# A change to a kernel

A Trainium2 kernel in raw Bass. Each change is traced through the code before it is run; then its result is given, and at the end why.

## The inputs

From the reference program:

~~~python
kernel_name = 'mk_early_fusion_d1_tok_img768_r4_b605f3'
~~~

The reference program's inputs, by name, type and shape:

~~~text
x: float32 [32, 3, 96, 96]
txt: float32 [32, 128, 192]
L0_tok_ln_gamma: float32 [3840]
L0_tok_ln_beta: float32 [3840]
L0_tok_W: float32 [192, 3840]
L0_tok_b: float32 [192]
L0_attn_w_key: float32 [512, 192]
L0_attn_w_value: float32 [512, 192]
L0_attn_w_query: float32 [512, 192]
L0_attn_w_gate: float32 [8, 192]
L0_attn_w_out: float32 [192, 512]
L0_ffn_norm_w: float32 [192]
L0_ffn_router_w: float32 [8, 192]
L0_ffn_gate_w: float32 [8, 384, 192]
L0_ffn_up_w: float32 [8, 384, 192]
L0_ffn_down_w: float32 [8, 192, 384]
~~~

## The kernel

This version passes the check below. Parts that the changes do not touch are left out, as marked.

~~~python
import itertools
from contextlib import ExitStack
import concourse.bass as bass
from concourse import mybir
ALU = mybir.AluOpType
ACT = mybir.ActivationFunctionType
AX = mybir.AxisListType
F32 = mybir.dt.float32
F32R = mybir.dt.float32r
BF16 = mybir.dt.bfloat16
I32 = mybir.dt.int32
U32 = mybir.dt.uint32
P = 128
B = 32
D = 192
# ... lines 16 to 21 left out
SEQ = 164
TQ = 4
TILES = SEQ // TQ
PTILES = NPATCH // TQ
# ... lines 26 to 28 left out
CT_TILES = CHUNK // TQ
CHUNKS = -(-SEQ // CHUNK)
# ... lines 31 to 33 left out
NE = 8
DE = 384
FC = DE // P
REGION = TILES * P + P
SLOTS = TILES * 2 + NE - 1
TAB = SLOTS + 2
D1 = P
D2 = D - P
LN_EPS = 1e-5
RMS_EPS = 1e-6
DECAY = 0.95
WRITE = 0.1
C_KEY, C_TOK = 0, CHUNKS
C_MASK = C_TOK + TILES
C_STAT = C_MASK + CHUNK
C_EXP = C_STAT + 24
# ... lines 50 to 56 stand in the diff
C_ALL = C_ONE + 2
WCOLS = 30
# ... lines 59 to 67 stand in the diff
UNITS = DOWN_UNITS + 3 * NE
RING = 3
LN_GROUPS = ((9, 17), (17, 25), (25, 33), (33, 41), (0, 9))
XBUF = 3
TURNS = 2 * CHUNKS
class Steps:
    def __init__(self, eng, sem):
        self.eng, self.sem, self.base, self.n = eng, sem, 0, 0
    def mark(self, ins):
        self.n += 1
        return ins.then_inc(self.sem, 1)
    def wait(self):
        self.eng.wait_ge(self.sem, self.base + self.n)
    def wait_apart(self):
        self.wait()
        self.eng.nop(nofuse=True)
    def link(self, ins):
        self.mark(ins)
        self.wait()
def build(nc, pixels, bands, text, W, bias, attn_w, par, norm_w, router_w, gu_w, down_w, consts, out):
    with ExitStack() as ctx:
# ... lines 89 to 91 left out
        def at(name, shape, dt, offset):
            return nc.alloc_sbuf_tensor_at(name, shape, dt, offset=offset)
# ... lines 94 to 98 left out
        def sb(name, shape, dt=F32):
            n = 4 if dt != BF16 else 2
            for s in shape[1:]:
                n *= s
            return at(name, shape, dt, room(n))
        def sem(name):
            return ctx.enter_context(nc.semaphore(name))
        r_w = room(NE * 3 * 2 * DE * 4 + NE * FC * 2 * D * 4)
# ... lines 107 to 122 left out
        r_wd = r_w + NE * 3 * 2 * DE * 4
        wa = at("wa", [P, NE * 3 * 2 * DE], F32R, r_w)
        wa5 = wa[:].rearrange("p (e r w f) -> p e r w f", e=NE, r=3, w=2)
        wd = at("wd", [P, NE * FC * 2 * D], F32R, r_wd)
        wd4 = wd[:].rearrange("p (g h d) -> p g h d", h=2, d=D)
        ring = [at(f"ring{i}", [P, DE], F32, r_gh + 18688 + 1536 * i) for i in range(RING)]
        wcT = at("wcT", [P, 24, 193], F32, r_kv)
        rw8 = at("rw8", [NE, D], F32, r_kv + 18560)
        nw8 = at("nw8", [NE, D], F32, r_kv + 19328)
        biasr = at("biasr", [1, D], F32, r_kv + 20096)
        rowsb = at("rowsb", [2, 2, D], F32, r_kv + 20864)
        keysT = at("keysT", [DH, 2, CHUNKS, P], F32, r_kv)
        valsT = at("valsT", [DH, 2, CHUNKS, P], F32, r_kv + 2 * CHUNKS * P * 4)
        hres = at("hres", [P, TILES * D], F32, r_hres)
        sm = at("sm", [P, 512], F32, r_gh + 4096)
        arow = [at(f"arow{i}", [P, D], F32, r_gh + 6144 + 768 * i) for i in range(2)]
        crow = [at(f"crow{i}", [P, XC], F32, r_gh + 7680 + 800 * i) for i in range(2)]
        xfd = [at(f"xf{p}", [P, CT_TILES, DROW], F32, r_gh + 9280 + 3136 * p) for p in range(XBUF)]
        r_ffn = r_kv
        xh = [at(f"xh{i}", [P, 2 * P], F32R, r_ffn + 1024 * i) for i in range(2)]
        xl = [at(f"xl{i}", [P, 2 * P], F32R, r_ffn + 2048 + 1024 * i) for i in range(2)]
        sg = [at(f"sg{i}", [P, DE], F32, r_ffn + 4096 + 1536 * i) for i in range(2)]
        hh = [at(f"hh{i}", [P, DE], F32, r_ffn + 7168 + 1536 * i) for i in range(2)]
        hth = [at(f"hth{i}", [P, DE], F32R, r_ffn + 10240 + 1536 * i) for i in range(2)]
# ... lines 147 to 153 stand in the diff
        slotf = sb("slotf", [P, 3, TAB])
# ... lines 155 to 163 stand in the diff
        ident = sb("ident", [P, P])
        ltri = sb("ltri", [P, P], BF16)
        onesb = sb("onesb", [P, P], BF16)
        scb = sb("scb", [P, 2, D])
# ... lines 168 to 173 left out
        selr = sb("selr", [P, 2, PTILES, TQ])
# ... lines 175 to 185 left out
        mvt = sb("mvt", [P, TILES, 2])
        lt = sb("lt", [P, 6, TILES])
        std1, rstd1, den1, a1, b1, aD = (lt[:, k, :] for k in range(6))
        stats2 = sb("stats2", [P, 4, 6])
        mv2 = sb("mv2", [P, 4, 2])
        sq = sb("sq", [P, 2, 4])
        rs = sb("rs", [P, CHUNKS, 2, 4])
        bb = sb("bb", [P, CHUNKS, 2, 4])
# ... lines 194 to 200 stand in the diff
        r_xT0 = room(4096)
        xT = [at("xT0", [DH, 2, 512], F32, r_xT0), at("xT1", [DH, 2, 512], F32, r_gh)]
        tmp = [at(f"tmp{i}", [P, D], F32, r_xT0 + 2048 + 768 * i) for i in range(2)]
        zrow = sb("zrow", [P, DROW])
        oh = sb("oh", [P, 64])
        ohm = sb("ohm", [P, 64])
        eb = sb("eb", [P, NE, 5], BF16)
        ecs = sb("ecs", [P, NE, 5], BF16)
# ... lines 209 to 217 stand in the diff
        bank.append(ctx.enter_context(nc.psum_tensor("bank7", [P, 512], F32)))
        pair4 = pair[:].rearrange("p (k w) -> p k w", k=2)[:, :, 0:2 * AC].rearrange("p k (j w) -> p k j w", j=2)
        RK = 2 * AC
# ... lines 221 to 248 left out
        s_v2, s_sd2, s_s2, s_xf = sem("var2"), sem("std2"), sem("rstd2"), sem("xf_ready")
        s_e, s_pf, s_pos, s_upd = (sem(n) for n in ("onehots", "prefix_mm", "positions", "residual_ready"))
        s_scat = [[sem(f"scattered{p}_{j}") for j in range(4)] for p in range(XBUF)]
        s_hi, s_lo, s_cnt = sem("expert_high"), sem("expert_low"), sem("counts_ready")
        s_cread, s_tab, s_zf = sem("counts_mm"), sem("table"), sem("tail_zeroed")
        s_xs = [sem(f"xs_in{i}") for i in range(2)]
        s_ys = [sem(f"y_stored{i}") for i in range(2)]
        s_xst, s_xh, s_xlo, s_gu, s_sg, s_hh = (sem(n) for n in (
            "xsT_mm", "xsT_high", "xsT_low", "gate_up_mm", "silu", "hidden"))
# ... lines 258 to 268 stand in the diff
            return NH // 2 * (h % 2) + h // 2
        def wcol(dr):
            return 6 * (dr + 1) + (0, 0, 3, 6)[dr + 1]
        def pipeline(eng, step, parts, ahead, peel=0):
            first, last = -max(ahead), SLOTS - 1 - min(ahead)
            lo = -min(ahead) + (-min(ahead)) % 2 + peel
            n = (SLOTS - max(ahead) - lo) // 2
            def there(k):
                return "".join(p for p, a in zip(parts, ahead) if 0 <= k + a < SLOTS)
            for k in range(first, lo):
                step(k, k % 2, there(k))
            with eng.Fori(0, n) as i:
# ... lines 281 to 284 left out
        def nt(c):
            return min(CT_TILES, TILES - CT_TILES * c)
        def scattered(c):
            return 32 * (c // XBUF)
# ... lines 289 to 307 stand in the diff
                sp.dma_start(wraw[:, 15 * i:15 * i + 15, :], W[:, 15 * i:15 * i + 15, :]).then_inc(s_wraw[i], 16)
            for i in range(2):
                sp.dma_start(imgT[:, 2 * i:2 * i + 2], pixels[:, 2 * i:2 * i + 2]).then_inc(s_img[i], 16)
            for i in range(2):
                sp.dma_start(band[i][:], bands[:, i]).then_inc(s_band[i], 16)
            sp.dma_start(imgT[:, 4:6], pixels[:, 4:6]).then_inc(s_img[2], 16)
            sp.dma_start(hres3[:, PTILES:TILES, :], text).then_inc(s_txt, 16)
            sp.wait_ge(s_wprep, 1)
            sp.wait_ge(s_row, 1)
            for q in range(TQ):
                sp.dma_start(x0[32 * q:32 * q + 32, :], text[32 * q]).then_inc(s_x0, 16)
            sp.dma_start(imgT[:, 6:8], pixels[:, 6:8]).then_inc(s_img[3], 16)
            sp.dma_start(aw[:], attn_w).then_inc(s_attw, 16)
            for i in range(2):
                sp.wait_ge(s_sq, 12 + 9 * i)
                sp.dma_start(band[i][:], bands[:, 2 + i]).then_inc(s_band[2 + i], 16)
            sp.wait_ge(s_sq, 30)
            sp.wait_ge(s_pat, PTILES)
            sp.dma_start(wd4[:, :, 1, :].bitcast(F32), down_w).then_inc(s_rawd, 16)
# ... lines 327 to 342 stand in the diff
                for j in range(4):
                    n = len([c for c in range(p, CHUNKS, XBUF) if 4 * c + j < TILES])
                    sp.wait_ge(s_scat[p][j], 32 * n)
# ... lines 346 to 355 stand in the diff
                for b in range(2):
                    load_slot(2 * i + 2 + b, b)
            if SLOTS % 2:
# ... lines 359 to 369 stand in the diff
            act.dma_start(qpar[:], par).then_inc(s_par, 16)
            act.dma_start(cst[:], consts).then_inc(s_cst, 16)
            act.dma_start(biasr[:], bias).then_inc(s_bias, 16)
# ... lines 373 to 375 left out
            def square(out, src, k):
                nc.scalar.activation(out, src, ACT.Square, accum_out=sc[:, k // 12, k % 12:k % 12 + 1]).then_inc(s_sq, 1)
                act.wait_ge(s_sq, next(square_n))
# ... lines 379 to 391 left out
            def std_text(g):
                a, b = LN_GROUPS[g]
                act.wait_ge(s_v1, g + 1)
                nc.scalar.activation(std1[:, a:b], mvt[:, a:b, 1], ACT.Sqrt, bias=cst[:, C_EPS:C_EPS + 1]).then_inc(s_sd1, 1)
            def add_norm(g):
                act.wait_ge(s_r1, g + 1)
                for t in range(*LN_GROUPS[g]):
                    nc.scalar.activation(hres3[:, t, :], hres3[:, t, :], ACT.Identity, scale=a1[:, t:t + 1],
                                         bias=b1[:, t:t + 1]).then_inc(s_h1, 1)
            for p in range(9):
# ... lines 402 to 404 left out
                nc.scalar.activation(sd2[:, p:p + 1], sd2[:, 16 + p:17 + p], ACT.Sqrt).then_inc(s_psd, 1)
# ... lines 406 to 409 left out
                if p == 5:
                    act.wait_ge(s_v0, 1)
                    nc.scalar.activation(sx[:, 0:1], mv0[:, 1:2], ACT.Sqrt, bias=cst[:, C_EPS:C_EPS + 1]).then_inc(s_sd0, 1)
# ... lines 413 to 430 left out
            nc.scalar.copy(k0T[:, :, 0:HEAD_S], bank[4][:, 0:4 * HEAD_S].rearrange("p (k s) -> p k s", k=4)).then_inc(s_k0head, 1)
            act.wait_ge(s_gs, 1)
            nc.scalar.activation(kgate[:], gsum[:], ACT.Sigmoid).then_inc(s_g8out, 1)
            def xT_out(c, half):
# ... lines 435 to 437 left out
                w = P * min(2, nt(c) - 2 * half)
                nc.scalar.copy(xT[c % 2][:, :, 256 * half:256 * half + w],
                               bank[1][0:DH, :].rearrange("p (m s) -> p m s", m=2)[:, :, 0:w]).then_inc(s_xT, 1)
            for g in range(2):
                act.wait_ge(s_kv, 2 * NH + NH + g - 1)
                nc.scalar.copy(keysT[:, :, 0:3, 64 * g:64 * g + 64],
# ... lines 444 to 446 left out
            def rows(c):
# ... lines 448 to 450 left out
                nc.scalar.activation(crow[c % 2][:], bank[7][:, D:D + XC], ACT.Copy,
                                     scale=kgate[:, c:c + 1]).then_inc(s_rows, 1)
                nc.scalar.copy(arow[c % 2][:], bank[7][:, 0:D]).then_inc(s_rows, 1)
            def state_out(c):
                act.wait_ge(s_nu, c)
                nc.scalar.copy(nst[c % 2][:, :, 0:XC], bank[4][0:DH, 0:2 * XC].rearrange("p (m d) -> p m d", m=2)
                               ).then_inc(s_ns, 1)
# ... lines 458 to 474 stand in the diff
                                         scale=rs[:, c, 1, j:j + 1], bias=bb[:, c, 1, j:j + 1]).then_inc(s_xf, 1)
            def add_norm2(c):
                for j in range(nt(c)):
                    t = hres3[:, 4 * c + j, :]
                    nc.scalar.activation(t, t, ACT.Identity, scale=a2[:, c, j:j + 1],
                                         bias=bb[:, c, 0, j:j + 1]).then_inc(s_upd, 1)
            def high(n):
                if unit(n) is None:
# ... lines 483 to 485 left out
                    ins = nc.scalar.copy(wd4[:, g, 0, :], wd4[:, g, 1, :].bitcast(F32))
                else:
                    e, k = unit(n)
                    if k == 0:
                        act.wait_ge(s_rawm[e], 16)
                        ins = nc.scalar.activation(wa5[:, e, 0], wa5[:, e, 1].bitcast(F32), ACT.Copy, scale=nwab[:, 0:1])
                    else:
                        r = 2 * e + k - 1
                        act.wait_ge(s_rawr[r % RING], 32 * (r // RING + 1))
                        ins = nc.scalar.activation(wa5[:, e, 2, k - 1], ring[r % RING][:], ACT.Copy, scale=nwab[:, 1:2])
                ins.then_inc(s_hi, 1)
            act.wait_ge(s_kgr, 1)
# ... lines 498 to 503 stand in the diff
                    high(n)
                if c + 1 < CHUNKS and nt(c + 1) > 2:
                    xT_out(c + 1, 1)
# ... lines 507 to 510 left out
                for n in turn_units(2 * c + 1):
                    high(n)
                if c + 2 < CHUNKS:
                    rows(c + 2)
# ... lines 515 to 520 stand in the diff
                if "x" in parts:
                    act.wait_ge(s_xst, k + 3)
                    nc.scalar.copy(xh[b][:], bank[5][:, 0:2 * P]).then_inc(s_xh, 1)
# ... lines 524 to 526 left out
                if "h" in parts:
                    act.wait_ge(s_ht, k + 1)
                    nc.scalar.copy(hth[b][:], bank[4][:, 0:DE]).then_inc(s_hth, 1)
                if "t" in parts:
                    o = 1 - b
# ... lines 532 to 546 stand in the diff
            pool.memset(ident[:], 0.0).then_inc(s_pool, 1)
            pool.memset(onesb[:], 1.0).then_inc(s_pool, 1)
            pool.memset(ltri[:], 1.0).then_inc(s_pool, 1)
            pool.wait_ge(s_pool, 4)
            pool.affine_select(out=ident[:], in_=ident[:], compare_op=ALU.not_equal, fill=1.0, base=0,
                               pattern=[[-1, P]], channel_multiplier=1)
            pool.affine_select(out=ltri[:], in_=ltri[:], compare_op=ALU.is_gt, fill=0.0, base=0,
                               pattern=[[1, P]], channel_multiplier=-1).then_inc(s_cons, 1)
            def scatter(c):
# ... lines 556 to 561 stand in the diff
                            ap=posu[c % XBUF][:, 2 * j + k:2 * j + k + 1], axis=0), xfd[c % XBUF][:, j, :], None
                            ).then_inc(s_scat[c % XBUF][j], 16)
            for c in range(CHUNKS):
# ... lines 565 to 576 stand in the diff
                store(SLOTS - 1, 0)
        @block.tensor
        def _(pe):
# ... lines 580 to 586 left out
            pe.matmul(bank[4][0:2, 0:D], cst[0:1, C_ONE:C_ONE + 2], biasr[:], start=False, stop=True).then_inc(s_row, 1)
# ... lines 588 to 701 left out
            def scores(c):
                w = P * nt(c)
                pe.wait_ge(s_xT, 2 * c + (nt(c) + 1) // 2)
# ... lines 705 to 716 left out
            def ranks(c):
# ... lines 718 to 720 left out
                pe.matmul(o, onesb[:], ecs[:, :, 0:nt(c)], start=False, stop=True).then_inc(s_pf, 1)
# ... lines 722 to 780 left out
            def step(k, b, parts="xght"):
                if "x" in parts:
                    pe.wait_ge(s_xs[b], 16 * (k - b + 4))
# ... lines 784 to 826 left out
        def _(v):
# ... lines 828 to 831 left out
            for dr in range(-1, 3):
# ... lines 833 to 835 left out
                st.mark(v.tensor_tensor(wcT[:, k:k + 6, 0:D], wraw[:, w:w + 6, :],
                                        gb[:, w:w + 6, 0].unsqueeze(2).to_broadcast([P, 6, D]), ALU.mult))
                if dr in (0, 1):
                    st.wait()
                    for s in range(2):
                        a = 64 * (1 - s)
                        for c in range(CH):
                            dst = wcT[a:a + 64, k + 3 * s + c, 0:D]
                            st.mark(v.scalar_tensor_tensor(out=dst, in0=wraw[a:a + 64, w + 6 + c, :],
                                                           scalar=gb[a:a + 64, w + 6 + c, 0:1], in1=dst,
                                                           op0=ALU.mult, op1=ALU.add))
            st.wait()
            v.memset(zrow[:], 0.0).then_inc(s_wprep, 1)
# ... lines 849 to 851 left out
            v.tensor_tensor(rowsb[:], bank[4][0:2, 0:D].unsqueeze(1).to_broadcast([2, 2, D]),
                            ident[0:2, 0:2].unsqueeze(2).to_broadcast([2, 2, D]), ALU.mult).then_inc(s_rowm, 1)
            v.wait_ge(s_rw8, 32)
            st.link(v.tensor_tensor(rw8[:], rw8[:], nw8[:], ALU.mult))
            st.link(v.tensor_reduce(rwm[:], rw8[:], AX.X, ALU.add))
            st.link(v.tensor_scalar(rwm[:], rwm[:], 1.0 / D, None, ALU.mult))
            v.tensor_scalar(rw8[:], rw8[:], rwm[:], None, ALU.subtract).then_inc(s_router, 1)
# ... lines 859 to 866 stand in the diff
            st.mark(v.memset(ecs[:], 0.0))
            v.memset(x0T[:], 0.0).then_inc(s_zpad, 1)
            st.wait()
            v.wait_ge(s_spread, 2)
            st.mark(v.tensor_copy(scb[:].rearrange("p k d -> p (k d)"), bank[4][:, 0:2 * D]))
            router = bank[7][0:DH, 0:2 * NE].rearrange("p (m e) -> p m e", m=2)
# ... lines 873 to 879 stand in the diff
                mean, var, q, rs = (sd2[:, 25 + k:26 + k] for k in range(4))
                v.wait_ge(s_pat, p + 1)
                v.wait_ge(s_sq, 4 * min(p + 1, 3) + 3 * max(0, p - 2))
                st.mark(v.tensor_scalar(mean, acc[:, D:D + 1], -1.0 / PFEAT, None, ALU.mult))
                st.link(v.tensor_reduce(var, sc[:, j, 3 * i + 1:3 * i + 5], AX.X, ALU.add))
                st.link(v.tensor_tensor(q, mean, mean, ALU.mult))
                st.link(v.tensor_scalar(var, var, 1.0 / PFEAT, LN_EPS, ALU.mult, ALU.add))
                v.tensor_tensor(sd2[:, 16 + p:17 + p], var, q, ALU.subtract).then_inc(s_pv, 1)
                t = tmp[p % 2]
                v.scalar_tensor_tensor(out=t[:], in0=sumwb, scalar=mean, in1=acc[:, 0:D],
                                       op0=ALU.mult, op1=ALU.add).then_inc(s_patout, 1)
                v.wait_ge(s_patout, p + 1)
                v.wait_ge(s_psd, p + 1)
                st.link(v.reciprocal(rs, sd2[:, p:p + 1]))
                for q4 in range(4):
                    tt = GRID * (3 * (q4 // 2) + i) + 3 * (q4 % 2) + j
                    a, o = 32 * q4, 32 * (tt % TQ)
                    ins = v.scalar_tensor_tensor(out=hres3[o:o + 32, tt // TQ, :], in0=t[a:a + 32, :],
                                                 scalar=rs[a:a + 32, :], in1=constb[a:a + 32, :],
                                                 op0=ALU.mult, op1=ALU.add)
                ins.then_inc(s_ptok, 1)
            def bn1(tiles, at):
# ... lines 902 to 912 left out
            def scale1(g):
                a, b = LN_GROUPS[g]
                v.wait_ge(s_sd1, g + 1)
                st.wait()
# ... lines 917 to 919 left out
                v.scalar_tensor_tensor(out=b1[:, a:b], in0=mvt[:, a:b, 0], scalar=-1.0, in1=rstd1[:, a:b],
                                       op0=ALU.mult, op1=ALU.mult).then_inc(s_r1, 1)
                st.link(v.reciprocal(den1[:, a:b], den1[:, a:b]))
                st.mark(v.tensor_tensor(aD[:, a:b], den1[:, a:b], cst[:, C_TOK + a:C_TOK + b], ALU.mult))
            for p in range(9):
# ... lines 925 to 929 left out
                if p == 4:
# ... lines 931 to 937 left out
                    v.tensor_tensor(wq, wq, wqm[:].unsqueeze(2).to_broadcast([P, 4, D]), ALU.subtract).then_inc(s_wqc, 1)
                if p == 5:
# ... lines 940 to 942 left out
                    v.tensor_scalar(x0n[:], x0[:], mv0[:, 0:1], sx[:, 2:3], ALU.subtract, ALU.mult).then_inc(s_x0n, 1)
                    v.wait_ge(s_ptok, 6)
                    st.mark(bn1(EARLY, 0))
                if p == 7:
                    v.wait_ge(s_x0t, 1)
                    v.wait_ge(s_zpad, 1)
                    v.tensor_copy(x0T[:, :, NPATCH:SEQ].rearrange("p m (n q) -> p m q n", q=TQ),
                                  bank[2][0:DH, 0:2 * P].rearrange("p (m q n) -> p m q n", m=2, q=TQ)).then_inc(s_x0T, 1)
            v.wait_ge(s_ptok, PTILES)
            st.wait()
# ... lines 953 to 957 left out
            v.tensor_tensor(selr[:, 1], sel, b1[:, 0:PTILES].unsqueeze(2).to_broadcast([P, PTILES, TQ]), ALU.mult).then_inc(s_rsel, 1)
# ... lines 959 to 970 left out
            v.tensor_reduce(gsum[:], gpick[:], AX.X, ALU.add).then_inc(s_gs, 1)
# ... lines 972 to 976 left out
            v.tensor_tensor(kgate[:], kgate[:], cst[:, C_KEY:C_KEY + CHUNKS], ALU.mult).then_inc(s_kgr, 1)
# ... lines 978 to 983 left out
            st.wait()
            def mask(c):
                w = P * nt(c)
                v.wait_ge(s_sc, c + 1)
                v.tensor_tensor(sm[:, 0:w].rearrange("p (t b) -> p t b", b=B),
                                bank[0][:, 0:w].rearrange("p (t b) -> p t b", b=B),
                                cst[:, C_MASK:C_MASK + TQ * nt(c)].unsqueeze(2).to_broadcast([P, TQ * nt(c), B]),
                                ALU.mult).then_inc(s_sm, 1)
            def residual(c):
                for j in range(nt(c)):
# ... lines 994 to 996 left out
                    v.scalar_tensor_tensor(out=hres3[:, n, :], in0=pair4[:, j // 2, j % 2, 0:D], scalar=aD[:, n:n + 1],
                                           in1=hres3[:, n, :], op0=ALU.mult, op1=ALU.add).then_inc(s_h2, 1)
            def sums(c):
                a, b = -(-nt(c) // 2), min(2, nt(c))
                zz = z[:, 0:nt(c), :].rearrange("p (k j) e -> p k j e", k=a)
                st.link(v.tensor_tensor(zz, pair4[:, 0:a, 0:b, D:XC],
                                        aD[:, 4 * c:4 * c + nt(c)].rearrange("p (k j) -> p k j", k=a).unsqueeze(3)
                                        .to_broadcast([P, a, b, NE]), ALU.mult))
                v.tensor_tensor(zz, pair4[:, 0:a, 0:b, XC:AC], zz, ALU.add).then_inc(s_z, 1)
            def stats_2(c):
                v.wait_ge(s_h2, 4 * c + nt(c))
                for j in range(nt(c)):
                    st.mark(v.bn_stats(stats2[:, j, :], hres3[:, 4 * c + j, :]))
                st.wait_apart()
                for j in range(nt(c)):
                    ins = v.bn_aggr(mv2[:, j, :], stats2[:, j, :])
                ins.then_inc(s_v2, 1)
            def picks(c):
                n = nt(c)
                v.wait_ge(s_z, c + 1)
# ... lines 1017 to 1023 stand in the diff
                for j in range(n):
                    st.mark(v.max_index(i8[:, j, :], t8[:, j, :], z[:, j, :]))
                st.wait()
# ... lines 1027 to 1029 left out
                st.link(v.tensor_tensor(ohv.rearrange("p (a e) -> p a e", e=NE),
                                        cst[:, C_EXP:C_EXP + NE].unsqueeze(1).to_broadcast([P, 2 * n, NE]),
                                        fi.unsqueeze(2).to_broadcast([P, 2 * n, NE]), ALU.is_equal))
                o4 = ohv.rearrange("p (j k e) -> p j k e", k=2, e=NE)
                st.link(v.tensor_tensor(eb[:, :, 1:1 + n].rearrange("p e j -> p j e"), o4[:, :, 0, :], o4[:, :, 1, :], ALU.add))
                v.tensor_tensor_scan(ecs[:].rearrange("p e j -> p (e j)"), smask[:].rearrange("p e j -> p (e j)"),
                                     eb[:].rearrange("p e j -> p (e j)"), 0.0, ALU.mult, ALU.add).then_inc(s_e, 1)
                v.wait_ge(s_e, c + 1)
            def places(c):
                n, x = nt(c), c % XBUF
# ... lines 1040 to 1042 left out
                st.link(v.tensor_tensor(ohm[:, 0:16 * n].rearrange("p (j k e) -> p j k e", k=2, e=NE),
                                        oh[:, 0:16 * n].rearrange("p (j k e) -> p j k e", k=2, e=NE),
                                        bank[6][:, RK:RK + NE * n].rearrange("p (e j) -> p j e", e=NE).unsqueeze(2)
                                        .to_broadcast([P, n, 2, NE]), ALU.mult))
                st.link(v.tensor_reduce(rk, ohm[:, 0:16 * n].rearrange("p (a e) -> p a e", e=NE), AX.X, ALU.add))
                if c >= XBUF:
                    for j in range(n):
                        v.wait_ge(s_scat[x][j], scattered(c))
                v.scalar_tensor_tensor(out=posu[x][:, 0:2 * n], in0=fi, scalar=float(REGION), in1=rk,
                                       op0=ALU.mult, op1=ALU.add).then_inc(s_pos, 1)
# ... lines 1053 to 1063 stand in the diff
                    raw = wd4[:, 6 * n:6 * n + 6, 1, :]
                    ins = v.tensor_tensor(raw, raw.bitcast(F32), wd4[:, 6 * n:6 * n + 6, 0, :].bitcast(F32), ALU.subtract)
                else:
                    e, k = unit(n)
                    if k == 0:
                        raw = wa5[:, e, 1]
                        ins = v.scalar_tensor_tensor(out=raw, in0=raw.bitcast(F32), scalar=nwab[:, 0:1],
                                                     in1=wa5[:, e, 0].bitcast(F32), op0=ALU.mult, op1=ALU.subtract)
                    else:
                        both = wa5[64:P, e, 2, k - 1, :]
                        ins = v.scalar_tensor_tensor(out=both, in0=ring[(2 * e + k - 1) % RING][64:P, :], scalar=nwab[64:P, 1:2],
                                                     in1=both.bitcast(F32), op0=ALU.mult, op1=ALU.subtract)
                ins.then_inc(s_lo, 1)
            mask(0)
            for c in range(CHUNKS):
                for n in turn_units(2 * c):
# ... lines 1080 to 1085 stand in the diff
                    mask(c + 1)
                places(c)
# ... lines 1088 to 1093 stand in the diff
            st.mark(v.tensor_scalar(cnt, bank[6][:, RK + 64:RK + 64 + NE], float(P - 1), None, ALU.add))
            v.tensor_copy(cti[:, 1, :], bank[6][:, RK + 64:RK + 64 + NE]).then_inc(s_cnt, 1)
            st.wait()
            st.link(v.tensor_copy(cti[:, 0, :], cnt))
            st.link(v.tensor_scalar(cti[:, 0, :], cti[:, 0, :], 7, None, ALU.arith_shift_right))
            st.link(v.tensor_copy(til, cti[:, 0, :]))
            st.link(v.tensor_tensor_scan(cum, one, til, 0.0, ALU.mult, ALU.add))
            st.link(v.tensor_tensor(fst, cum, til, ALU.subtract))
            sl = cst[:, C_SLOT:C_SLOT + TAB]
            past = tabf[:]
            st.link(v.tensor_tensor(past, sl.unsqueeze(2).to_broadcast([P, TAB, NE]),
                                    cum.unsqueeze(1).to_broadcast([P, TAB, NE]), ALU.is_ge))
            st.link(v.tensor_reduce(slotf[:, 0, :], past, AX.X, ALU.add))
            st.link(v.tensor_tensor(past, past, til.unsqueeze(1).to_broadcast([P, TAB, NE]), ALU.mult))
            st.link(v.tensor_reduce(slotf[:, 1, :], past, AX.X, ALU.add))
            st.link(v.tensor_tensor(slotf[:, 1, :], sl, slotf[:, 1, :], ALU.subtract))
            st.link(v.tensor_scalar(slotf[:, 2, :], slotf[:, 0, :], float(REGION // P), None, ALU.mult))
# ... lines 1111 to 1126 stand in the diff
                    o = 1 - b
                    v.wait_ge(s_sg, k + 2)
                    v.tensor_tensor(hh[o][:], sg[o][:], bank[2 * o + 1][:, 0:DE], ALU.mult).then_inc(s_hh, 1)
                if "h" in parts:
                    v.wait_ge(s_hth, k + 1)
                    v.tensor_tensor(htl[b][:], bank[4][:, 0:DE], hth[b][:].bitcast(F32), ALU.subtract).then_inc(s_htl, 1)
                if "t" in parts:
                    o = 1 - b
# ... lines 1135 to 1168 stand in the diff
def shape_constants():
    import numpy as np
    c = np.zeros((P, C_ALL), np.float64)
    p = np.arange(P)
# ... lines 1173 to 1175 left out
    for n in range(TILES):
        c[:, C_TOK + n] = DECAY ** (TQ * n + p // B)
    c[:, C_MASK:C_MASK + CHUNK] = step[:, None] < np.arange(CHUNK)[None]
    right = p >= 64
    for k in range(24):
        dr, s = k // 6 - 1, k // 3 % 2
        inner = (right if s == 0 else ~right) if dr in (0, 1) else np.zeros(P, bool)
# ... lines 1183 to 1191 stand in the diff
    c[:, C_EPS] = LN_EPS
    c[:, C_EPS + 1] = RMS_EPS * LN_EPS
    return c.astype(np.float32)
def lay_out(inputs):
    import numpy as np
    x, txt = inputs["x"], inputs["txt"]
    quads = np.zeros((TQ, B, CH, 64, 64), np.float32)
# ... lines 1199 to 1202 left out
    quads = quads.reshape(P, CH, 64, 64)
    def pieces(f):
        g = f.reshape(-1, 16, 16, PARTS * CH)
        cols = []
        for dr in range(-1, 3):
            y = 8 * ((dr + 1) % 2)
            for s in range(2):
                part = (1 if s == 0 else 3) if dr <= 0 else (4 if s == 0 else 2)
                for c in range(CH):
                    cols.append(g[:, y:y + 8, :, CH * part + c])
# ... lines 1213 to 1228 left out
    return {
        "pixels": quads.reshape(P, CH, 8, 8, 4, 16).transpose(5, 3, 2, 4, 1, 0).reshape(P, 8, 4, CH, P),
        "bands": quads.reshape(P, CH, 4, 16, 64).transpose(0, 2, 1, 3, 4),
        "text": txt.reshape(B, TILES - PTILES, TQ, D).transpose(2, 0, 1, 3).reshape(P, TILES - PTILES, D),
# ... lines 1233 to 1238 left out
        "gate_up_w": np.stack([inputs["L0_ffn_gate_w"], inputs["L0_ffn_up_w"]]).transpose(3, 1, 0, 2),
        "down_w": inputs["L0_ffn_down_w"].reshape(NE, D, FC, P).transpose(3, 0, 2, 1).reshape(P, NE * FC, D),
        "consts": shape_constants(),
    }
def kernel(**inputs):
    import numpy as np
# ... lines 1245 to 1247 left out
    arrays, args = {}, []
    laid = lay_out({name: np.asarray(inputs[name]) for name in _INS})
    for name in laid:
# ... lines 1251 to 1257 stand in the diff
~~~

## The check

Each version is built for the chip and then run in the instruction-level simulator with its race detector on. The run must end, and the outputs must be finite and agree with the reference within bounds. A version can fail by a data race, a semaphore race, a deadlock, NaN or inf, wrong values, a read of memory that it has not written, or a refusal by the build. The simulator fills memory that was never written with NaN and refuses most reads of bytes that still belong to an earlier tile.

## Change 1, to the kernel above

~~~diff
--- before.py
+++ after.py
@@ -50,7 +50,7 @@
 C_SLOT = C_EXP + NE
 C_DEST = C_SLOT + TAB
 C_PAD = C_DEST + TILES
-C_EPS = C_PAD + 2
+C_EPS = C_PAD + 1
 C_SEL = C_EPS + 2
 C_PICK = C_SEL + TQ
 C_ONE = C_PICK + CHUNK
@@ -59,9 +59,9 @@
 Q_GATE, Q_NORM, Q_GB = 0, 2 * P, 2 * P + 2
 Q_ALL = Q_GB + 2 * WCOLS
 EARLY = (0, 1, 2, 5, 6)
-DROW = D + 3
+DROW = D + 4
 TOKENS = B * SEQ
-GROUP = 4
+PADR = P
 XC = D + NE
 AC = XC + NE
 DOWN_UNITS = 4
@@ -147,7 +147,6 @@
         htl = [at(f"htl{i}", [P, DE], F32R, r_ffn + 13312 + 1536 * i) for i in range(2)]
         ysb = [at(f"ysb{i}", [P, D], F32, r_ffn + 16384 + 768 * i) for i in range(2)]
         ylo = [at(f"ylo{i}", [P, D], F32, r_ffn + 17920 + 768 * i) for i in range(2)]
-        yall = at("yall", [P, TILES * 2 * D], F32, r_w)
         r_fix = top[0]
         top[0] = r_gh
         tab = sb("tab", [P, 2, TAB], I32)
@@ -155,9 +154,8 @@
         tabf = sb("tabf", [P, TAB, NE])
         ct = sb("ct", [P, 8, NE])
         cti = sb("cti", [P, 2, NE], I32)
-        wts = sb("wts", [P, TILES * 2])
-        esum = sb("esum", [P, TILES])
-        dest = sb("dest", [P, SLOTS], U32)
+        slotw = sb("slotw", [P, 2 * TAB])
+        pickw = [sb(f"pickw{i}", [P, 2]) for i in range(2)]
         assert top[0] <= r_gh + 6144
         top[0] = r_fix
         cst = sb("cst", [P, C_ALL])
@@ -194,7 +192,9 @@
         a2 = sb("a2", [P, CHUNKS, 4])
         nst = [sb(f"nst{i}", [DH, 2, AC]) for i in range(2)]
         z = sb("z", [P, 4, NE])
-        top8 = sb("top8", [P, CHUNKS * 4 * 8])
+        top8 = sb("top8", [P, 4, 8])
+        te = sb("te", [P, 4, 8])
+        esum = sb("esum", [P, 4])
         i8 = sb("i8", [P, 4, 8], U32)
         idxf = sb("idxf", [P, TILES * 2])
         rankf = sb("rankf", [P, TILES * 2])
@@ -209,9 +209,8 @@
         smask = sb("smask", [P, NE, 5], BF16)
         posu = [sb(f"posu{p}", [P, 8], U32) for p in range(XBUF)]
         dnow = [sb(f"dnow{i}", [P, 1], U32) for i in range(2)]
-        xs = [sb(f"xs{i}", [P, 2 * P + 3]) for i in range(2)]
+        xs = [sb(f"xs{i}", [P, 2 * P + 4]) for i in range(2)]
         disp = nc.dram_tensor("disp", [(NE + 1) * REGION, DROW], F32, kind="Internal").ap()
-        ydram = nc.dram_tensor("ydram", [2 * TOKENS + 4 * P, D], F32, kind="Internal").ap()
         bank = [ctx.enter_context(nc.psum_tensor(f"bank{i}", [P, 512], F32)) for i in range(5)]
         pair = ctx.enter_context(nc.psum_tensor("pair", [P, 1024], F32))
         bank += [pair[:, 0:512], pair[:, 512:1024]]
@@ -258,11 +257,10 @@
         s_ht, s_hth, s_htl, s_dn, s_y = (sem(n) for n in (
             "hiddenT_mm", "hiddenT_high", "hiddenT_low", "down_mm", "y_ready"))
         s_ylo = sem("down_low_out")
-        s_exp, s_w, s_dest, s_dnow = (sem(n) for n in (
-            "softmax_exp", "weights_ready", "result_rows", "result_rows_copied"))
-        s_yg = [sem(f"results_in{i}") for i in range(-(-TILES // GROUP))]
-        s_fin, s_out = sem("final_ready"), [sem("out_stored_sp"), sem("out_stored_act")]
-        out_q = out.rearrange("b (n q) d -> q b n d", q=TQ)
+        s_ex, s_exp, s_wt, s_ln2 = (sem(n) for n in ("softmax_in", "softmax_exp", "weights_ready", "log_var2"))
+        s_pickw, s_slotw, s_dnow = (sem(n) for n in ("second_weight", "slot_weights", "result_rows_copied"))
+        s_base, s_pad = sem("residual_stored"), sem("pad_rows_stored")
+        out_q = out[PADR:PADR + TOKENS, :].rearrange("(b n q) d -> q b n d", b=B, q=TQ)
         hres3 = hres.rearrange("p (n d) -> p n d", d=D)
         block = ctx.enter_context(nc.Block())
         def seat(h):
@@ -289,19 +287,11 @@
         def unit(n):
             k = n - DOWN_UNITS
             return None if k < 0 else (k // 3, k % 3)
+        def rest_turn(r):
+            n = DOWN_UNITS + 3 * (r // 2) + r % 2 + 1
+            return next(t for t in range(TURNS) if n in turn_units(t))
         def turn_units(t):
             return range(t * UNITS // TURNS, (t + 1) * UNITS // TURNS)
-        def load_results(eng, t):
-            n = min(GROUP, TILES - t)
-            eng.dma_start(yall[:, 2 * D * t:2 * D * (t + n)].rearrange("p (n w) -> p n w", n=n),
-                          ydram[2 * P * t:2 * P * (t + n), :].rearrange("(n p k) d -> p n (k d)", p=P, k=2)
-                          ).then_inc(s_yg[t // GROUP], 16)
-        def store_results(eng, side):
-            for t in range(0, TILES, GROUP):
-                n = min(GROUP, TILES - t)
-                eng.wait_ge(s_fin, t + n)
-                for q in (2 * side, 2 * side + 1):
-                    eng.dma_start(out_q[q][:, t:t + n, :], hres3[32 * q:32 * q + 32, t:t + n, :]).then_inc(s_out[side], 16)
         @block.sync
         def _(sp):
             for i in range(2):
@@ -327,16 +317,31 @@
             for e in range(NE):
                 sp.dma_start(wa5[:, e, 1].bitcast(F32), gu_w[0:P, e]).then_inc(s_rawm[e], 16)
             sp.wait_ge(s_kv, 4 * NH)
+            def residual_out(c):
+                sp.wait_ge(s_upd, min(TILES, 4 * c + 4))
+                for q in range(TQ):
+                    sp.dma_start(out_q[q][:, 4 * c:4 * c + nt(c), :], hres3[32 * q:32 * q + 32, 4 * c:4 * c + nt(c), :]
+                                 ).then_inc(s_base, 16)
+            stored = 0
+            sp.dma_start(out[0:PADR, :], zrow[:, 0:D]).then_inc(s_pad, 16)
             for r in range(2 * NE):
+                while stored + 2 < rest_turn(r) // 2:
+                    residual_out(stored)
+                    stored += 1
                 if r >= RING:
                     sp.wait_ge(s_lo, DOWN_UNITS + 3 * ((r - RING) // 2) + (r - RING) % 2 + 2)
                 for half in range(2):
                     sp.dma_start(ring[r % RING][64 * half:64 * half + 64, :], gu_w[P:D, r // 2, r % 2]).then_inc(s_rawr[r % RING], 16)
             sp.dma_start(disp[NE * REGION:NE * REGION + P, :], zrow[:]).then_inc(s_zf, 16)
+            while stored < CHUNKS - 2:
+                residual_out(stored)
+                stored += 1
             sp.wait_ge(s_cnt, 1)
             for e in range(NE):
                 n = sp.value_load(cti[0:1, 1, e:e + 1], min_val=0, max_val=TILES * P)
                 sp.dma_start(disp[bass.ds(n + e * REGION, P), :], zrow[:]).then_inc(s_zf, 16)
+            for c in range(CHUNKS - 2, CHUNKS):
+                residual_out(c)
             sp.wait_ge(s_zf, 16 * (NE + 1))
             sp.wait_ge(s_tab, 1)
             for p in range(XBUF):
@@ -346,10 +351,10 @@
             def load_slot(s, b, first=False):
                 if not first:
                     sp.wait_ge(s_xst, s - 1)
-                    sp.wait_ge(s_dest, s - 1)
+                    sp.wait_ge(s_slotw, s - 1)
                 row = sp.value_load(tab[0:1, 0, bass.ds(s, 1)], min_val=0, max_val=NE * REGION)
                 sp.dma_start(xs[b][:, 0:D], disp[bass.ds(row, P), 0:D]).then_inc(s_xs[b], 16)
-                sp.dma_start(xs[b][:, D:2 * P + 3], disp[bass.ds(row, P), D1:DROW]).then_inc(s_xs[b], 16)
+                sp.dma_start(xs[b][:, D:2 * P + 4], disp[bass.ds(row, P), D1:DROW]).then_inc(s_xs[b], 16)
             load_slot(0, 0, True)
             load_slot(1, 1, True)
             with sp.Fori(0, SLOTS // 2 - 1) as i:
@@ -359,11 +364,6 @@
                 load_slot(SLOTS - 1, 0)
             for b in range(2):
                 sp.wait_ge(s_ys[b], 16 * ((SLOTS + 1 - b) // 2))
-            for g in range(0, TILES, 2 * GROUP):
-                load_results(sp, g)
-            store_results(sp, 0)
-            for side in range(2):
-                sp.wait_ge(s_out[side], 16 * 2 * -(-TILES // GROUP))
         @block.scalar
         def _(act):
             steps = Steps(act, s_act)
@@ -458,17 +458,21 @@
             def std2(c):
                 act.wait_ge(s_v2, c + 1)
                 v = mv2[:, 0:nt(c), 1]
-                nc.scalar.activation(sq[:, 0, 0:nt(c)], v, ACT.Sqrt, bias=cst[:, C_EPS:C_EPS + 1])
-                nc.scalar.activation(sq[:, 1, 0:nt(c)], v, ACT.Sqrt, scale=1.0 + RMS_EPS,
-                                     bias=cst[:, C_EPS + 1:C_EPS + 2]).then_inc(s_sd2, 1)
+                nc.scalar.activation(sq[:, 0, 0:nt(c)], v, ACT.Ln, bias=cst[:, C_EPS:C_EPS + 1])
+                nc.scalar.activation(sq[:, 1, 0:nt(c)], v, ACT.Ln, scale=1.0 + RMS_EPS,
+                                     bias=cst[:, C_EPS + 1:C_EPS + 2]).then_inc(s_ln2, 1)
+                act.wait_ge(s_ln2, c + 1)
+                nc.scalar.activation(rs[:, c, :, 0:nt(c)], sq[:, :, 0:nt(c)], ACT.Exp, scale=-0.5).then_inc(s_sd2, 1)
+            def softmax_exp(c):
+                act.wait_ge(s_ex, c + 1)
+                nc.scalar.activation(te[:, 0:nt(c), :], te[:, 0:nt(c), :], ACT.Exp).then_inc(s_exp, 1)
             def norm2(c):
                 act.wait_ge(s_s2, c + 1)
                 n, x = nt(c), c % XBUF
                 if c >= XBUF:
                     for j in range(n):
                         act.wait_ge(s_scat[x][j], scattered(c))
-                nc.scalar.copy(xfd[x][:, 0:n, D + 1:DROW],
-                               cst[:, C_DEST + 4 * c:C_DEST + 4 * c + n].unsqueeze(2).to_broadcast([P, n, 2]))
+                nc.scalar.copy(xfd[x][:, 0:n, D + 3], cst[:, C_DEST + 4 * c:C_DEST + 4 * c + n])
                 nc.scalar.copy(xfd[x][:, 0:n, D], idxf[:, 8 * c:8 * c + 2 * n].rearrange("p (j k) -> p j k", k=2)[:, :, 0])
                 for j in range(n):
                     nc.scalar.activation(xfd[c % XBUF][:, j, 0:D], hres3[:, 4 * c + j, :], ACT.Identity,
@@ -498,6 +502,8 @@
             rows(0)
             rows(1)
             for c in range(CHUNKS):
+                if c:
+                    softmax_exp(c - 1)
                 if c + 1 < CHUNKS:
                     xT_out(c + 1, 0)
                 for n in turn_units(2 * c):
@@ -515,6 +521,7 @@
                 if c:
                     add_norm2(c - 1)
                 std2(c)
+            softmax_exp(CHUNKS - 1)
             norm2(CHUNKS - 1)
             add_norm2(CHUNKS - 1)
             def step(k, b, parts="xsht"):
@@ -532,15 +539,10 @@
                     act.wait_ge(s_dn, k)
                     if not isinstance(k, int) or k > 2:
                         act.wait_ge(s_y, k - 2)
-                    nc.scalar.copy(ylo[o][:], bank[6 + o][:, D:2 * D]).then_inc(s_ylo, 1)
+                    act.wait_ge(s_slotw, k)
+                    nc.scalar.activation(ylo[o][:], bank[6 + o][:, D:2 * D], ACT.Copy,
+                                         scale=slotw[:, bass.ds(2 * k - 2, 1)]).then_inc(s_ylo, 1)
             pipeline(act, step, "xsht", (2, 1, 0, -1), peel=2)
-            for b in range(2):
-                act.wait_ge(s_ys[b], 16 * ((SLOTS + 1 - b) // 2))
-            for g in range(GROUP, TILES, 2 * GROUP):
-                load_results(act, g)
-            act.wait_ge(s_w, 1)
-            nc.scalar.activation(top8[:, 0:8 * TILES], top8[:, 0:8 * TILES], ACT.Exp).then_inc(s_exp, 1)
-            store_results(act, 1)
         @block.gpsimd
         def _(pool):
             pool.memset(onesf[:], 1.0).then_inc(s_pool, 1)
@@ -556,6 +558,8 @@
                 pool.wait_ge(s_pos, c + 1)
                 for j in range(nt(c)):
                     pool.wait_ge(s_xf, 4 * c + j + 1)
+                    if j == 0:
+                        pool.wait_ge(s_wt, c + 1)
                     pool.nop(nofuse=True)
                     for k in range(2):
                         pool.indirect_dma_start(disp, bass.IndirectOffsetOnAxis(
@@ -565,12 +569,18 @@
                 scatter(c)
             def store(k, b):
                 pool.wait_ge(s_y, k + 1)
-                pool.tensor_copy(dnow[b][:], dest[:, bass.ds(k, 1)]).then_inc(s_dnow, 1)
+                pool.tensor_copy(dnow[b][:], slotw[:, bass.ds(2 * k + 1, 1)]).then_inc(s_dnow, 1)
+                if not isinstance(k, int) or k:
+                    pool.wait_ge(s_ys[1 - b], 8 * (k + b))
                 pool.wait_ge(s_dnow, k + 1)
                 pool.nop(nofuse=True)
-                pool.indirect_dma_start(ydram, bass.IndirectOffsetOnAxis(ap=dnow[b][:], axis=0),
-                                        ysb[b][:], None).then_inc(s_ys[b], 16)
-            with pool.Fori(0, SLOTS // 2) as i:
+                pool.indirect_dma_start(out, bass.IndirectOffsetOnAxis(ap=dnow[b][:], axis=0),
+                                        ysb[b][:], None, compute_op=ALU.add).then_inc(s_ys[b], 16)
+            pool.wait_ge(s_pad, 16)
+            pool.wait_ge(s_base, 16 * TQ * CHUNKS)
+            for b in range(2):
+                store(b, b)
+            with pool.Fori(1, SLOTS // 2) as i:
                 for b in range(2):
                     store(2 * i + b, b)
             if SLOTS % 2:
@@ -859,8 +869,6 @@
             st.mark(v.memset(eb[:], 0.0))
             st.link(v.memset(smask[:], 1.0))
             st.mark(v.memset(smask[:, :, 0:1], 0.0))
-            st.mark(v.memset(top8[:], 0.0))
-            st.mark(v.memset(rs[:], 1.0))
             st.mark(v.memset(mv0[:], 1.0))
             for i in range(2):
                 st.mark(v.memset(nst[i][:], 0.0))
@@ -873,7 +881,7 @@
             for i in range(2):
                 st.mark(v.tensor_copy(nst[i][:, :, XC:AC], router))
             v.tensor_copy(rwsc[:], router).then_inc(s_ns, 1)
-            st.link(v.tensor_copy(zrow[:, D + 1:DROW], cst[:, C_PAD:C_PAD + 2]))
+            st.link(v.tensor_copy(zrow[:, D + 3:DROW], cst[:, C_PAD:C_PAD + 1]))
             def patch_out(p):
                 i, j = p // 3, p % 3
                 acc = bank[p % 2]
@@ -1017,7 +1025,7 @@
                 if c:
                     st.mark(v.tensor_copy(eb[:, :, 0], ecs[:, :, 4]))
                 v.nop(nofuse=True)
-                t8 = top8[:, 32 * c:32 * c + 8 * n].rearrange("p (j e) -> p j e", e=8)
+                t8 = top8
                 for j in range(n):
                     st.mark(v.max(t8[:, j, :], z[:, j, :]))
                 st.wait_apart()
@@ -1053,11 +1061,25 @@
             def scale2(c):
                 n = nt(c)
                 v.wait_ge(s_sd2, c + 1)
-                st.link(v.reciprocal(rs[:, c, :, 0:n], sq[:, :, 0:n]))
                 st.mark(v.tensor_scalar(a2[:, c, 0:n], rs[:, c, 0, 0:n], 1.0, None, ALU.add))
                 v.scalar_tensor_tensor(out=bb[:, c, :, 0:n], in0=mv2[:, 0:n, 0].unsqueeze(1).to_broadcast([P, 2, n]),
                                        scalar=-1.0, in1=rs[:, c, :, 0:n], op0=ALU.mult, op1=ALU.mult).then_inc(s_s2, 1)
+                st.link(v.tensor_tensor(te[:, 0:n, :], top8[:, 0:n, :], top8[:, 0:n, 0:1].to_broadcast([P, n, 8]), ALU.subtract))
+                v.tensor_tensor(te[:, 0:n, :], te[:, 0:n, :], rs[:, c, 1, 0:n].unsqueeze(2).to_broadcast([P, n, 8]),
+                                ALU.mult).then_inc(s_ex, 1)
                 v.wait_ge(s_s2, c + 1)
+            def weights(c):
+                n, x = nt(c), c % XBUF
+                v.wait_ge(s_exp, c + 1)
+                st.link(v.tensor_reduce(esum[:, 0:n], te[:, 0:n, :], AX.X, ALU.add))
+                st.mark(v.reciprocal(esum[:, 0:n], esum[:, 0:n]))
+                st.link(v.tensor_tensor(te[:, 0:n, 2], te[:, 0:n, 1], te[:, 0:n, 0], ALU.subtract))
+                if c >= XBUF:
+                    for j in range(n):
+                        v.wait_ge(s_scat[x][j], scattered(c))
+                st.mark(v.tensor_tensor(xfd[x][:, 0:n, D + 1], te[:, 0:n, 2], esum[:, 0:n], ALU.mult))
+                v.tensor_tensor(xfd[x][:, 0:n, D + 2], te[:, 0:n, 0], esum[:, 0:n], ALU.mult).then_inc(s_wt, 1)
+                st.wait()
             def low(n):
                 v.wait_ge(s_hi, n + 1)
                 if unit(n) is None:
@@ -1080,6 +1102,8 @@
                     low(n)
                 residual(c)
                 sums(c)
+                if c:
+                    weights(c - 1)
                 picks(c)
                 stats_2(c)
                 if c + 1 < CHUNKS:
@@ -1088,6 +1112,7 @@
                 for n in turn_units(2 * c + 1):
                     low(n)
                 scale2(c)
+            weights(CHUNKS - 1)
             v.wait_ge(s_cread, 1)
             cnt, til, cum, fst, one = (ct[:, k, :] for k in range(5))
             st.mark(v.memset(one, 1.0))
@@ -1111,16 +1136,21 @@
             st.link(v.tensor_tensor(slotf[:, 1, :], slotf[:, 1, :], slotf[:, 2, :], ALU.add))
             st.link(v.tensor_scalar(slotf[:, 1, :], slotf[:, 1, :], float(P), float(NE * REGION), ALU.mult, ALU.min))
             st.link(v.tensor_scalar(slotf[:, 0, :], slotf[:, 0, :], float(NE - 1), None, ALU.min))
+            for i in range(2):
+                st.mark(v.memset(pickw[i][:], 0.0))
             st.mark(v.tensor_copy(tab[:, 0, :], slotf[:, 1, :]))
             v.tensor_copy(tab[:, 1, :], slotf[:, 0, :]).then_inc(s_tab, 1)
             st.wait()
             def step(k, b, parts="xght"):
                 if "x" in parts:
                     v.wait_ge(s_xst, k + 3)
-                    v.scalar_tensor_tensor(out=dest[:, bass.ds(k + 2, 1)], in0=xs[b][:, 2 * P:2 * P + 1],
+                    v.scalar_tensor_tensor(out=pickw[b][:, 0:1], in0=xs[b][:, 2 * P:2 * P + 1],
                                            scalar=slotf[:, 0, bass.ds(k + 2, 1)],
-                                           in1=xs[b][:, 2 * P + 1 + b:2 * P + 2 + b],
-                                           op0=ALU.not_equal, op1=ALU.add).then_inc(s_dest, 1)
+                                           in1=xs[b][:, 2 * P + 1:2 * P + 2],
+                                           op0=ALU.not_equal, op1=ALU.mult).then_inc(s_pickw, 1)
+                    v.wait_ge(s_pickw, k + 3)
+                    v.tensor_tensor(slotw[:, bass.ds(2 * k + 4, 2)], pickw[b][:], xs[b][:, 2 * P + 2:2 * P + 4],
+                                    ALU.add).then_inc(s_slotw, 1)
                     v.wait_ge(s_xh, k + 3)
                     v.tensor_tensor(xl[b][:], bank[5][:, 0:2 * P], xh[b][:].bitcast(F32), ALU.subtract).then_inc(s_xlo, 1)
                 if "g" in parts:
@@ -1135,34 +1165,9 @@
                     v.wait_ge(s_ylo, k)
                     if not isinstance(k, int) or k > 2:
                         v.wait_ge(s_ys[o], 8 * (k - 1 - o))
-                    v.tensor_tensor(ysb[o][:], bank[6 + o][:, 0:D], ylo[o][:], ALU.add).then_inc(s_y, 1)
+                    v.scalar_tensor_tensor(out=ysb[o][:], in0=bank[6 + o][:, 0:D], scalar=slotw[:, bass.ds(2 * k - 2, 1)],
+                                           in1=ylo[o][:], op0=ALU.mult, op1=ALU.add).then_inc(s_y, 1)
             pipeline(v, step, "xght", (2, 1, 0, -1), peel=2)
-            t4 = top8[:].rearrange("p (c j e) -> p c j e", j=4, e=8)
-            t3 = top8[:, 0:8 * TILES].rearrange("p (n e) -> p n e", e=8)
-            st.link(v.tensor_tensor(t4, t4, rs[:, :, 1, :].unsqueeze(3).to_broadcast([P, CHUNKS, 4, 8]), ALU.mult))
-            st.link(v.tensor_copy(esum[:], t3[:, :, 0]))
-            v.tensor_tensor(t3, t3, esum[:].unsqueeze(2).to_broadcast([P, TILES, 8]), ALU.subtract).then_inc(s_w, 1)
-            v.wait_ge(s_exp, 1)
-            st.link(v.tensor_reduce(esum[:], t3, AX.X, ALU.add))
-            st.link(v.reciprocal(esum[:], esum[:]))
-            st.link(v.tensor_tensor(wts[:].rearrange("p (n k) -> p n k", k=2), t3[:, :, 0:2],
-                                    esum[:].unsqueeze(2).to_broadcast([P, TILES, 2]), ALU.mult))
-            v.wait_ge(s_upd, TILES)
-            for n in range(TILES):
-                if n % GROUP == 0:
-                    v.wait_ge(s_yg[n // GROUP], 16)
-                if n % 2 == 0:
-                    pair = range(n, min(n + 2, TILES))
-                    for k in range(2):
-                        for a in pair:
-                            t, y = hres[:, D * a:D * (a + 1)], yall[:, 2 * D * a + D * k:2 * D * a + D * k + D]
-                            ins = v.scalar_tensor_tensor(out=t, in0=y, scalar=wts[:, 2 * a + k:2 * a + k + 1], in1=t,
-                                                         op0=ALU.mult, op1=ALU.add)
-                            if k:
-                                ins.then_inc(s_fin, 1)
-                            else:
-                                st.mark(ins)
-                        st.wait()
 _INS = ['x', 'txt', 'L0_tok_ln_gamma', 'L0_tok_ln_beta', 'L0_tok_W', 'L0_tok_b', 'L0_attn_w_key', 'L0_attn_w_value',
         'L0_attn_w_query', 'L0_attn_w_gate', 'L0_attn_w_out', 'L0_ffn_norm_w', 'L0_ffn_router_w', 'L0_ffn_gate_w',
         'L0_ffn_up_w', 'L0_ffn_down_w']
@@ -1183,9 +1188,8 @@
         c[:, C_STAT + k] = 1.0 + inner
     c[:, C_EXP:C_EXP + NE] = np.arange(NE)
     c[:, C_SLOT:C_SLOT + TAB] = np.arange(TAB)
-    c[:, C_DEST:C_DEST + TILES] = 2 * (P * np.arange(TILES)[None] + p[:, None])
-    c[:, C_PAD] = 2 * (TOKENS + p)
-    c[:, C_PAD + 1] = 2 * (TOKENS + P + p)
+    c[:, C_DEST:C_DEST + TILES] = PADR + SEQ * (p % B)[:, None] + p[:, None] // B + TQ * np.arange(TILES)[None]
+    c[:, C_PAD] = p
     c[:, C_SEL:C_SEL + TQ] = p[:, None] == B * np.arange(TQ)[None]
     c[:, C_PICK:C_PICK + CHUNK] = step[:, None] == np.arange(CHUNK)[None]
     c[0, C_ONE + 1] = 1.0
@@ -1251,7 +1255,7 @@
         a = np.ascontiguousarray(laid[name])
         arrays[f"in_{name}"] = a
         args.append(nc.dram_tensor(f"in_{name}", a.shape, mybir.dt.from_np(a.dtype), kind="ExternalInput").ap())
-    args.append(nc.dram_tensor("out_0", (B, SEQ, D), F32, kind="ExternalOutput").ap())
+    args.append(nc.dram_tensor("out_0", (PADR + TOKENS, D), F32, kind="ExternalOutput").ap())
     build(nc, *args)
     r = run_bass_kernel_spmd(nc, [arrays], core_ids=[0])
-    return r.results[0]["out_0"]
+    return r.results[0]["out_0"][PADR:].reshape(B, SEQ, D)
~~~

### Trace

1. Hunks, in order.
- Constants: `C_EPS` moves to `C_PAD + 1`; `DROW` becomes 196; `PADR` = 128 replaces `GROUP`.
- Buffers: `yall`, `wts`, `dest` and `ydram` go; `slotw` [P,182] and `pickw` arrive; `top8` shrinks to [P,4,8]; `te` is new; `esum` is [P,4]; `xs` has 260 columns.
- Semaphores: `s_w`, `s_dest`, `s_yg`, `s_fin`, `s_out` go; `s_ex`, `s_wt`, `s_ln2`, `s_pickw`, `s_slotw`, `s_base`, `s_pad` arrive.
- Sync: `residual_out` stores `hres3` into `out`, and `zrow` goes to the pad rows.
- Scalar: Ln/Exp instead of Sqrt, `softmax_exp`, weighted `ylo`.
- GpSimd: `scatter` also waits on `s_wt`; `store` accumulates into `out`.
- Vector: memsets dropped, `weights` added, `slotw` computed, final combine removed.
- Host: `C_DEST` and `C_PAD` values, output shape.

2. Sizes. The bases used are TILES = 41, CHUNKS = 11 (four tiles each, one in the last), SLOTS = 89, TAB = 91. `xfd` takes 4·196·4 = 3136 bytes, exactly its stride; 9280 + 3·3136 = 18688, where `ring` begins. In the overlay, 728 + 1092 + 2912 + 256 + 64 + 728 + 16 = 5796 bytes, under 6144 (348 to spare, and `room` rounding of seven or eight items to 32 bytes adds about 100). Elsewhere `top8` frees far more than `te` and `esum` take. `slotw` and `pickw` lie over `sm`; their first writes follow `v.wait_ge(s_cread, 1)`, a PE signal after the last score matmuls, so the old bytes are finished with.

3. Row format. `xs` columns 192..259 hold row columns 128..195. Hence 256 is the first expert index, 257 is w2−w1, 258 is w1 and 259 the destination. `pickw` column 0 becomes (index ≠ expert)·(w2−w1), column 1 stays 0, and the add gives (w1 or w2, destination). For a pad row, `zrow` holds 0,0,0,p, so the weight is 0 and the destination p. Destinations reach 5375, exact in fp32 before the cast into `dnow`.

4. Are destinations unique in one accumulating DMA? A slot has one expert, each token picks it once, and pad row n+i has destination i below 128 while tokens start at 128. At most 128 consecutive pad rows enter one slot. The Trainium skill says that a repeated index in an accumulating scatter loses additions; no repeat occurs here.

5. Can two accumulating stores overlap, since one token has two experts? `store(1,1)` waits `s_ys[0]` ≥ 8·2 = 16, store 0 complete. `store(2,0)` waits `s_ys[1]` ≥ 16. `store(3,1)` waits `s_ys[0]` ≥ 32. `store(88,0)` waits `s_ys[1]` ≥ 704 = 16·44. Every store begins after its predecessor's full count, as the Trainium skill demands of accumulates on the same bytes. `dnow[b]` is overwritten at k after store k−1 waited for store k−2, so that address read is over as well.

6. Is `out` initialised before the first accumulate? Pool executes `wait_ge(s_pad, 16)` and `wait_ge(s_base, 16 * TQ * CHUNKS)` = 704. Each `residual_out` gives 64. The ring loop issues while `stored + 2 < rest_turn(r) // 2`, at most 10, so stored ends at 8 or less; the next loop takes it to 9; the last issues 9 and 10. Eleven calls make 704, with only the total awaited. Chunk 10 waits `s_upd` ≥ min(41,44) = 41. The `s_pad` source `zrow[:, 0:D]` was zeroed before `s_wprep`, awaited earlier on sync.

7. Could `residual_out` stall a ring load that its own data needs? Before load r it needs chunks up to rest_turn/2 − 3, whose `add_norm2` runs on ScalarE in iteration rest_turn/2 − 2. Units there use earlier ring loads, already issued. After the ring, chunks 9 and 10 depend on nothing sync still has to send. No cycle.

8. Layout. `out_q` maps row 128 + 164b + 4n + q; `C_DEST` gives 128 + 164(p%32) + p//32 + 4t. They agree with `hres3[32*q:...]`, and `[PADR:]` strips the pad rows.

9. Normalisation. exp(−0.5·ln(var+eps)) equals the former reciprocal square root; both biases come from the shifted `C_EPS`. The wait on `s_ln2` c+1 follows the second Ln on a strict FIFO engine, before Exp reads `sq`. `mv2` is rewritten only after vector waited on `s_sd2`. The removed `rs` and `top8` memsets served reads over all 44 columns; every read is now `0:n`, and `te` is written `0:n` before use.

10. Softmax chain. `scale2(c)` links the subtract, then multiplies and increments `s_ex`. ScalarE runs `softmax_exp(c)` first thing in iteration c+1. `weights(c)` waits `s_exp` c+1 in vector's iteration c+1, before `scale2(c+1)` overwrites `te`. In `weights`, the sum is linked before `te[...,2]` is overwritten, and reciprocal and difference are both awaited before the products. Chunk 10 has its tail calls on both engines.

11. Does `s_wt` create a cycle? Scatter c needs `weights(c)` and `norm2(c)`, both iteration c+1. `places(c)` waits for scatter c−3, satisfied by iteration c−2 work; `weights(c-1)` and `norm2(c-1)` need scatter c−4. Nothing loops. `weights` repeats the `s_scat` wait before rewriting `xfd`, and its two columns are apart from ScalarE's.

12. Pipeline waits. At k = −2 vector waits `s_xst` ≥ 1, writes `pickw[0]`, waits `s_pickw` ≥ 1, then writes `slotw` 0:2 and raises `s_slotw` to 1. For slot k−1 ScalarE waits `s_slotw` ≥ k and reads column 2k−2; vector reads the same column after `s_ylo` ≥ k. Pool reads column 2k+1 after `s_y` ≥ k+1, behind that same chain. `load_slot(s)` waits `s_slotw` ≥ s−1, after the read of slot s−2's `xs`. Highest column is 177 of 182.

13. Operands and removals. Accumulation is issued from GpSimd, as the Trainium skill requires. The scaled ScalarE copy uses a pointer scale as `crow` does, here at a register offset; whether the builder objects cannot be seen. The vector op has one PSUM tensor. Removed final waits covered the removed loads, combine and output stores; sync still waits for both `s_ys` totals. Left-out lines cannot be checked for stale names.

14. Weighing: no fault survived. The riskiest access is the accumulate into `out`, closed by `pool.wait_ge(s_ys[1 - b], 8 * (k + b))` and the two base waits. The forecast is a pass, with residual doubt about the new scatter-add and unseen lines.

Verdict before the run: it passes the check (chance of passing: 83 in 100).

### Result

The version passed the check. It also gave the right result on a Trainium2 chip.

## Why change 1 passed

A near version deadlocked:

~~~text
DeadlockException: Deadlock detected!
simulate(): machine quiescent with 10 timeline(s) still parked — deadlock:
  Core 0: PL waits for an instruction of its own.
  The program has branches, so an instruction said to be still to come may never run.
  Core 0: PL is stuck at I-1641 (EventSemaphore, just before kernel.py:576): y_stored0 (Sem210) is 16 and must be >= 24. PL I-1671 (DMACopy, kernel.py:576) would add 16, but comes 11 instructions after this wait, on the same engine; 1 more instruction would add to it.
[cut]
~~~

From that version to this one:

~~~diff
--- before.py
+++ after.py
@@ -50,5 +50,6 @@
 C_SLOT = C_EXP + NE
 C_DEST = C_SLOT + TAB
-C_EPS = C_DEST + TILES
+C_PAD = C_DEST + TILES
+C_EPS = C_PAD + 1
 C_SEL = C_EPS + 2
 C_PICK = C_SEL + TQ
@@ -61,5 +62,5 @@
 DROW = D + 4
 TOKENS = B * SEQ
-PADR = 8
+PADR = P
 XC = D + NE
 AC = XC + NE
@@ -259,5 +260,5 @@
         s_ex, s_exp, s_wt, s_ln2 = (sem(n) for n in ("softmax_in", "softmax_exp", "weights_ready", "log_var2"))
         s_pickw, s_slotw, s_dnow = (sem(n) for n in ("second_weight", "slot_weights", "result_rows_copied"))
-        s_base, s_pad = sem("residual_stored"), sem("pad_row_stored")
+        s_base, s_pad = sem("residual_stored"), sem("pad_rows_stored")
         out_q = out[PADR:PADR + TOKENS, :].rearrange("(b n q) d -> q b n d", b=B, q=TQ)
         hres3 = hres.rearrange("p (n d) -> p n d", d=D)
@@ -323,5 +324,5 @@
                                  ).then_inc(s_base, 16)
             stored = 0
-            sp.dma_start(out[0:1, :], zrow[0:1, 0:D]).then_inc(s_pad, 16)
+            sp.dma_start(out[0:PADR, :], zrow[:, 0:D]).then_inc(s_pad, 16)
             for r in range(2 * NE):
                 while stored + 2 < rest_turn(r) // 2:
@@ -571,5 +572,5 @@
                 pool.tensor_copy(dnow[b][:], slotw[:, bass.ds(2 * k + 1, 1)]).then_inc(s_dnow, 1)
                 if not isinstance(k, int) or k:
-                    pool.wait_ge(s_ys[1 - b], 8 * (k + 1 - b) + 16 * b)
+                    pool.wait_ge(s_ys[1 - b], 8 * (k + b))
                 pool.wait_ge(s_dnow, k + 1)
                 pool.nop(nofuse=True)
@@ -881,4 +882,5 @@
                 st.mark(v.tensor_copy(nst[i][:, :, XC:AC], router))
             v.tensor_copy(rwsc[:], router).then_inc(s_ns, 1)
+            st.link(v.tensor_copy(zrow[:, D + 3:DROW], cst[:, C_PAD:C_PAD + 1]))
             def patch_out(p):
                 i, j = p // 3, p % 3
@@ -1188,4 +1190,5 @@
     c[:, C_SLOT:C_SLOT + TAB] = np.arange(TAB)
     c[:, C_DEST:C_DEST + TILES] = PADR + SEQ * (p % B)[:, None] + p[:, None] // B + TQ * np.arange(TILES)[None]
+    c[:, C_PAD] = p
     c[:, C_SEL:C_SEL + TQ] = p[:, None] == B * np.arange(TQ)[None]
     c[:, C_PICK:C_PICK + CHUNK] = step[:, None] == np.arange(CHUNK)[None]
~~~

The final combine became accumulating scatters into `out`, and a token's two experts lie in two slots, so two stores can add to the same row. The Trainium skill decides the case: an accumulate reads its destination and writes it later, and a write landing in between is lost. Each store must therefore wait for its predecessor's full count.

`pool.wait_ge(s_ys[1 - b], 8 * (k + b))` does this. `store(1, 1)` needs 16 on `s_ys[0]`, which store 0 supplies. `store(2, 0)` needs 16 on `s_ys[1]`, supplied by store 1. `store(88, 0)` needs 704, the sum of the 44 odd stores. Each threshold is what earlier stores give, no more.

The near version waited for `8 * (k + 1 - b) + 16 * b`. At `store(1, 1)` that is 8 + 16 = 24 on `s_ys[0]`, while only store 0 had added 16. The message shows exactly this: `y_stored0` is 16 and must be >= 24, and the next increment comes later on the same engine. The `b = 0` form was also too high: `store(2, 0)` would ask 24 of `s_ys[1]`, which holds 16 (not run).

Distinct pad destinations from `C_PAD` keep each scatter's indices unique, and the `s_pad` and `s_base` waits order the initial stores before the first add.

The trace in hindsight. The forecast was right. Step 5 decided it by evaluating the wait for stores 1, 2, 3 and 88: 16, 16, 32 and 704 on the opposite parity, each equal to what earlier stores supply. Steps 4 and 6 close the other two risks of the accumulate, repeated indices and unwritten rows. Step 2 rested on a left-out line for what the PE signals with `s_cread`, and step 11 on the unprinted `norm2` call in the loop. The result settles the doubts in steps 13 and 14 about the register-offset scale and the scatter-add being accepted by the build, and the chip run also gave the right result.

To carry over. When successive accumulating DMAs are chained through alternating semaphores on their issuing engine, evaluate the wait for the first store of each parity and for the last: it must equal the total of the earlier stores on that semaphore, since a larger value hangs and a smaller one lets two accumulates overlap.
